# A change to a kernel

A Trainium2 kernel in raw Bass for eight cores. Each change is traced through the code before it is run; then its result is given, and at the end why.

## The inputs

From the reference program:

~~~python
kernel_name = 'mk_seq_postln_d1_jaxref_2048_4446af'
def setup_inputs(seed: int = 0):
    np.random.seed(seed)
    _w = jnp.asarray
    def _L0_attn_setup():
        import jax, jax.numpy as jnp
        import numpy as np
        import math
        NUM_HEADS = 16
        BASE = 10000.0
        def _rope_tables(T, head_size, dtype):
            half = head_size // 2
            thetas = BASE ** (-jnp.arange(half, dtype=jnp.float32) / half)
            ang = jnp.arange(T, dtype=jnp.float32)[:, None] * thetas[None, :]
            return (jnp.sin(ang).astype(dtype), jnp.cos(ang).astype(dtype))
        def _apply_rope(x, sin, cos):
            x1 = x[..., 0::2]
            x2 = x[..., 1::2]
            r1 = x1 * cos - x2 * sin
            r2 = x1 * sin + x2 * cos
            return jnp.stack([r1, r2], axis=-1).reshape(x.shape)
        key = jax.random.key(seed)
        ks = jax.random.split(key, 5)
        B, T, C = (4, 2048, 2048)
        return {'x': jax.random.normal(ks[0], (B, T, C), dtype=jnp.float32), 'w_qkv': jax.random.normal(ks[1], (3 * C, C), dtype=jnp.float32) * (1.0 / math.sqrt(C)), 'b_qkv': jax.random.normal(ks[2], (3 * C,), dtype=jnp.float32) * 0.02, 'w_out': jax.random.normal(ks[3], (C, C), dtype=jnp.float32) * (1.0 / math.sqrt(C)), 'b_out': jax.random.normal(ks[4], (C,), dtype=jnp.float32) * 0.02}
    _L0_attn_in = _L0_attn_setup()
    def _L0_ffn_setup():
        import jax, jax.numpy as jnp
        import numpy as np
        ZERO_POINT = 128.0
        def _dequant(wq, scale):
            return (wq.astype(jnp.float32) - ZERO_POINT) * scale[:, None]
        key = jax.random.key(seed)
        ks = jax.random.split(key, 7)
        H, I = (2048, 8192)
        B, S = (2, 2048)
        hidden_state = jax.random.normal(ks[0], (B, S, H), dtype=jnp.float32)
        gate_w = jax.random.randint(ks[1], (I, H), 0, 256, dtype=jnp.int32)
        up_w = jax.random.randint(ks[2], (I, H), 0, 256, dtype=jnp.int32)
        down_w = jax.random.randint(ks[3], (H, I), 0, 256, dtype=jnp.int32)
        gate_scale = jax.random.uniform(ks[4], (I,), dtype=jnp.float32) * 0.02
        up_scale = jax.random.uniform(ks[5], (I,), dtype=jnp.float32) * 0.02
        down_scale = jax.random.uniform(ks[6], (H,), dtype=jnp.float32) * 0.02
        return {'hidden_state': hidden_state, 'gate_w': gate_w, 'gate_scale': gate_scale, 'up_w': up_w, 'up_scale': up_scale, 'down_w': down_w, 'down_scale': down_scale}
    _L0_ffn_in = _L0_ffn_setup()
    _d = {
        "L0_attn_x": _L0_attn_in["x"],
        "L0_attn_w_qkv": _L0_attn_in["w_qkv"],
        "L0_attn_b_qkv": _L0_attn_in["b_qkv"],
        "L0_attn_w_out": _L0_attn_in["w_out"],
        "L0_attn_b_out": _L0_attn_in["b_out"],
        "L0_ffn_gate_w": _L0_ffn_in["gate_w"],
        "L0_ffn_gate_scale": _L0_ffn_in["gate_scale"],
        "L0_ffn_up_w": _L0_ffn_in["up_w"],
        "L0_ffn_up_scale": _L0_ffn_in["up_scale"],
        "L0_ffn_down_w": _L0_ffn_in["down_w"],
        "L0_ffn_down_scale": _L0_ffn_in["down_scale"],
    }
    _x0 = _d["L0_attn_x"]
    _d["L0_attn_x"] = jax.random.normal(jax.random.fold_in(jax.random.key(seed), 1), (4, 4096, 2048), dtype=_x0.dtype)
    del _x0
    return _d
~~~

## The kernel

This version passes the check below. Parts that the changes do not touch are left out, as marked.

~~~python
import math
import numpy as np
import ml_dtypes
from contextlib import ExitStack
import concourse.bass as bass
import concourse.mybir as mybir
from concourse.bass_utils import run_bass_kernel_spmd
F32 = mybir.dt.float32
BF16 = mybir.dt.bfloat16
I32 = mybir.dt.int32
AF = mybir.ActivationFunctionType
ALU = mybir.AluOpType
AXX = mybir.AxisListType.X
B, T, C, H, D, DH = 4, 4096, 2048, 16, 128, 64
II = 8192
NCORE = 8
NTOK = 2048
NSLOT = 16
# ... lines 19 to 24 stand in the diff
    xP = dt("xP", [2, 4, 128, 16 * 512], F32, kind="ExternalInput").ap()
    xown = dt("xown", [NTOK, C], F32, kind="ExternalInput").ap()
# ... lines 27 to 30 left out
    bq_r = dt("bq_r", [128, H], F32, kind="ExternalInput").ap()
    bk_r = dt("bk_r", [128, H], F32, kind="ExternalInput").ap()
# ... lines 33 to 40 left out
    cos_in = dt("cos_in", [128, T], F32, kind="ExternalInput").ap()
    sin_in = dt("sin_in", [128, T], F32, kind="ExternalInput").ap()
# ... lines 43 to 45 left out
    k_sp = dt("k_sp", [8, 2, 128, T], BF16, kind="Internal").ap()
    q_sp = dt("q_sp", [8, 2, 128, NTOK], BF16, kind="Internal").ap()
    v_sp = dt("v_sp", [H, 128, 32, 128], BF16, kind="Internal").ap()
    hcD = dt("hcD", [7, 2, 128, 32, 512], BF16, kind="Internal").ap()
    dcD = dt("dcD", [2, 7, 128, 32, 512], BF16, kind="Internal").ap()
# ... lines 51 to 54 left out
    def sem(name):
        return EO(nc.semaphore(name))
    def sb(es, name, shape, dtype):
        return es.enter_context(nc.sbuf_tensor(name, shape, dtype))
# ... lines 59 to 67 left out
    eps_sb = sb(eso, "eps_sb", [128, 1], F32)
# ... lines 69 to 71 left out
    with nc.Block() as block:
# ... lines 73 to 77 left out
        def const_sp(E):
            for dst, src in ((bqr_sb, bq_r), (bkr_sb, bk_r), (gsc_sb, gsc_in),
                             (usc_sb, usc_in)):
                E.dma_start(out=dst[:], in_=src).then_inc(c_sp, 16)
            E.wait_ge(c_sp, 64)
        def const_dve(E):
            E.memset(allones[:], 1.0)
            E.memset(eps_sb[:], EPS).then_inc(c_dve, 1)
            E.wait_ge(c_dve, 1)
# ... lines 87 to 112 stand in the diff
            jobs = [(m, 'k', m, 0, sub) for sub in range(2) for m in range(4)]
            load0, last_job = [], []
            for m, (kind, i, half) in enumerate(strips):
                nsub, nslot = (4, 2) if kind == 'v' else (2, 1)
                if m >= 4:
                    jobs += [(m, kind, i, half, sub) for sub in range(nsub)]
                load0.append(len(last_job))
                last = max(n for n in range(len(jobs)) if jobs[n][0] == m)
                last_job += [last] * nslot
            NL = len(last_job)
            own_rope = len([j for j in jobs if j[1] != 'v' and j[3] == 0])
            ropes = [sum(1 for j in jobs[:n] if j[1] != 'v') for n in range(len(jobs) + 1)]
            vals = [sum(1 for j in jobs[:n] if j[1] == 'v') for n in range(len(jobs) + 1)]
            def pool(E):
                def wload(l):
                    m = max(k for k in range(len(strips)) if load0[k] <= l)
                    kind, i, half = strips[m]
                    src = {'k': wkP, 'q': wqP, 'v': wvP}[kind]
                    r = i * 2 + l - load0[m] if kind == 'v' else i
                    if l >= 4:
                        E.wait_ge(proj, 2 * (last_job[l - 4] + 1))
                    E.dma_start(out=wr[l % 4][:], in_=src[r]).then_inc(w_in[l % 4], 16)
                def xload(half, g):
                    E.dma_start(out=xr[half][:, g].rearrange("p k c -> p (k c)"),
                                in_=xP[half, g]).then_inc(x_in[half][g], 16)
                wload(0)
                xload(0, 0)
                xload(0, 1)
                wload(1)
                wload(2)
                wload(3)
                xload(0, 2)
                xload(0, 3)
                for g in range(4):
                    xload(1, g)
                for l in range(4, NL):
                    wload(l)
            def sp(E):
# ... lines 151 to 160 stand in the diff
                    if kind == 'v' and sub == 0:
                        if nv >= 2:
                            E.wait_ge(vadd, 4 * (vals[n] - 4))
                        E.dma_start(out=bvs[nv % 2][:], in_=bv_bc_in[:, i * 512:(i + 1) * 512]
                                    ).then_inc(bv_in[nv % 2], 16)
# ... lines 166 to 171 stand in the diff
                        E.wait_ge(rope, 2 * ropes[n + 1])
                    t0 = half * 2048 + sub * 1024
                    if kind == 'v':
# ... lines 175 to 189 stand in the diff
                    if n >= 2 and jobs[n - 2][1] == 'v':
# ... lines 191 to 194 left out
                    if sub == 0:
# ... lines 196 to 208 left out
                    else:
                        w = wr[l % 4][:].rearrange("p (k s c) -> p k s c", k=16, s=2)
                        for side in range(2):
                            for g in range(2):
                                if m in (0, 19):
                                    E.wait_ge(x_in[half][sub * 2 + g], 16)
                                for k in range(16):
                                    q = side * 2 + g
                                    mm = E.matmul(p[:, q * 512:(q + 1) * 512],
                                                  w[:, k, side, :],
                                                  xr[half][:, sub * 2 + g, k, :],
                                                  start=(k == 0), stop=(k == 15))
                            mm.then_inc(proj, 1)
# ... lines 222 to 234 stand in the diff
                            E.tensor_tensor(
# ... lines 236 to 239 left out
                                ALU.add).then_inc(vadd, 1)
# ... lines 241 to 248 stand in the diff
                        E.wait_ge(proj, 2 * n + 1)
                        E.scalar_tensor_tensor(rt[0][:], p[:, 0:1024], b_sb[:, 2 * i:2 * i + 1],
                                               cosT[:, cs], ALU.add, ALU.mult).then_inc(mul, 1)
                        E.scalar_tensor_tensor(rt[1][:], p[:, 0:1024], b_sb[:, 2 * i:2 * i + 1],
                                               sinT[:, cs], ALU.add, ALU.mult).then_inc(mul, 1)
                        E.wait_ge(proj, 2 * n + 2)
                        E.scalar_tensor_tensor(rt[2][:], p[:, 1024:2048],
                                               b_sb[:, 2 * i + 1:2 * i + 2],
                                               sinT[:, cs], ALU.add, ALU.mult).then_inc(mul, 1)
                        E.scalar_tensor_tensor(rt[3][:], p[:, 1024:2048],
# ... lines 259 to 266 stand in the diff
                        E.wait_ge(mul, 4 * nr)
                        E.tensor_tensor(o[:, 1024:2048], rt[1][:], rt[3][:], ALU.add
                                        ).then_inc(rope, 1)
            with nc.Block() as block:
                block.gpsimd(pool)
                block.sync(sp)
                block.tensor(tensor)
                block.vector(vector)
# ... lines 275 to 280 stand in the diff
        nA11, A22, A12, nA21 = w[:, 0], w[:, 1], wraw[:, 1], wraw[:, 2]
        if n < 4:
# ... lines 283 to 286 left out
            dst, src, sg = ((nA11, wraw[:, 0], -1.0), (A22, wraw[:, 3], 1.0),
                            (A12, A12, 1.0), (nA21, nA21, -1.0))[n]
            E.tensor_scalar(dst, src, sg, -128.0 * sg, ALU.mult, ALU.add).then_inc(wprep, 1)
        else:
            if n == 4:
                E.wait_ge(wprep, 9 * q + 4)
            slot, a, c = ((2, A12, nA11), (3, A22, nA21), (4, nA11, A22),
                          (5, nA21, nA11), (6, A12, A22))[n - 4]
            E.tensor_tensor(w[:, slot], a, c, ALU.subtract).then_inc(wprep, 1)
# ... lines 296 to 299 left out
    wo_in = [sem(f"wo_in{i}") for i in range(4)]
# ... lines 301 to 309 stand in the diff
            rc = [sb(es, f"rc{i}", [128, 512], F32) for i in range(2)]
# ... lines 311 to 314 left out
            vf = [woT[:, 12 + i, :] for i in range(2)]
# ... lines 316 to 322 stand in the diff
            vf_out = [sem(f"vf_out{i}") for i in range(2)]
# ... lines 324 to 333 left out
            steps = [(h, band, jp) for h in range(H) for band in range(4)
                     for jp in range(4 + 4 * band)]
            NP, PER = len(steps), 40
            c0s = [max(0, jp - 4 * band) * 128 for h, band, jp in steps]
# ... lines 338 to 344 stand in the diff
            fill = [max(0, min(NF, NF * (cols[P + 1] - cols[FILL0]) // (cols[FILL1] - cols[FILL0])))
# ... lines 346 to 349 left out
            for P in range(NP + SLAG + 1):
# ... lines 351 to 353 left out
                if P >= SLAG and P - SLAG < NP and final[P - SLAG]:
# ... lines 355 to 357 left out
            def pool(E):
                def xload(j):
                    if j >= 2:
                        E.wait_ge(fproj, 4 * (j - 1))
                    E.dma_start(out=xf[j % 2].rearrange("p k c -> p (k c)"),
                                in_=xP[j // 4, j % 4]).then_inc(xf_in[j % 2], 16)
                E.wait_ge(wsum, 8)
                for i in range(2):
                    E.dma_start(out=wf[:, 8 * i:8 * i + 8].rearrange("p k c -> p (k c)"),
                                in_=wvP[6 + i]).then_inc(wf_in, 16)
                xload(0)
                xload(1)
                for j in range(8):
                    E.wait_ge(fadd, 4 * (j + 1))
                    b0 = 4 * j
                    E.dma_start(out=v_sp[12:16, :, b0:b0 + 4, :].rearrange(
                                    "h p b d -> p h (b d)"),
                                in_=vf[j % 2].rearrange("p (h c) -> p h c", h=4)
                                ).then_inc(vf_out[j % 2], 16)
                    if j + 2 < 8:
                        xload(j + 2)
                for i in range(2):
                    E.wait_ge(vf_out[i], 16 * 4)
                for i in range(4):
                    E.dma_start(out=woT[:, 4 * i:4 * i + 4, :].rearrange("p d c -> p (d c)"),
                                in_=woP[i]).then_inc(wo_in[i], 16)
# ... lines 384 to 405 stand in the diff
                def slot_free(e):
# ... lines 407 to 410 left out
                def scores(P):
                    h, band, jp = steps[P]
                    hb, c0, e = h % 2, c0s[P], step_slot[P]
                    if band == 0 and jp == 0:
                        E.wait_ge(kqv_in[hb], 80 * (h // 2 + 1))
                    slot_free(e)
                    for u in range(2):
                        kcol = u * 2048 + jp * 128
                        mm = E.matmul(sps[e % 2][:, u * 512 + c0:u * 512 + 512],
                                      Kh[hb][:, kcol:kcol + 128],
# ... lines 421 to 423 left out
                def weigh(P):
                    h, band, jp = steps[P]
                    hb, B, c0 = h % 2, band_of(P), c0s[P]
# ... lines 427 to 437 left out
                def sums(P):
                    B = band_of(P)
# ... lines 440 to 472 left out
            def scalar(E):
                scale = 1.0 / math.sqrt(D)
                for P in range(NP + SLAG + 1):
                    if P < NP:
                        c0, e = c0s[P], step_slot[P]
                        if P >= RING:
                            E.wait_ge(wsum, P - RING + 1)
                            E.wait_ge(accd, P - RING + 1)
# ... lines 481 to 485 left out
                    if P >= SLAG and P - SLAG < NP and final[P - SLAG]:
                        B = band_of(P - SLAG)
# ... lines 488 to 497 left out
            def vector(E):
# ... lines 499 to 510 left out
                for P in range(NP + NLAG + 1):
                    if P < NP:
# ... lines 513 to 519 left out
                        if jp == 0:
                            if B >= 2:
                                E.wait_ge(score, sum_slot[B - 2] + 1)
                            E.tensor_copy(acc[B % 2][:], pt[P % RING][:]).then_inc(accd, 1)
# ... lines 524 to 528 left out
                    if P >= NLAG and P - NLAG < NP and final[P - NLAG]:
                        h, band, jp = steps[P - NLAG]
                        B = band_of(P - NLAG)
                        E.wait_ge(recip, B + 1)
                        E.wait_ge(wsum, P - NLAG + 1)
# ... lines 534 to 546 left out
    def phase_outproj():
        es = ExitStack()
        with es:
# ... lines 550 to 554 left out
            mv2 = sb(es, "mv2", [128, 4], F32)
            sd1 = sb(es, "sd1", [128, 2], F32)
            rstd = sb(es, "rstd", [128, 2], F32)
            nmr = sb(es, "nmr", [128, 2], F32)
# ... lines 559 to 566 left out
            aggr = sem("aggr_o")
            sdev = sem("sdev_o")
            rcp = sem("rcp_o")
            shift = sem("shift_o")
            norm = sem("norm_o")
# ... lines 572 to 574 left out
            def sp(E):
                E.dma_start(out=bo_bc[:], in_=bo_bc_in).then_inc(b_in, 16)
                for tb in range(16):
                    if tb >= 2:
                        E.wait_ge(radd, 2 * (tb - 1))
                    E.dma_start(out=xot[tb % 2][:], in_=xown[tb * 128:(tb + 1) * 128, :]
                                ).then_inc(x_in[tb % 2], 16)
                    if tb:
                        E.wait_ge(norm, tb)
                        E.dma_start(out=y1tm_sp[tb - 1], in_=y1nst[(tb - 1) % 2][:]
                                    ).then_inc(y1_out[(tb - 1) % 2], 16)
                E.wait_ge(norm, 16)
                E.dma_start(out=y1tm_sp[15], in_=y1nst[1][:]).then_inc(y1_out[1], 16)
                E.wait_ge(y1_out[0], 128)
                E.wait_ge(y1_out[1], 128)
            def tensor(E):
                def transposes(tb):
                    E.wait_ge(norm, tb + 1)
# ... lines 593 to 616 left out
            def vector(E):
                E.wait_ge(b_in, 16)
                for tb in range(16):
                    tp = tb % 2
                    for fh in range(2):
# ... lines 622 to 624 left out
                        if tb >= 2:
                            E.wait_ge(norm, tb - 1)
# ... lines 627 to 637 left out
                    E.bn_aggr(mv2[:, tp * 2:tp * 2 + 2], bn6[:, tp * 24:(tp + 1) * 24]
                              ).then_inc(aggr, 1)
                    E.wait_ge(sdev, tb + 1)
                    E.reciprocal(rstd[:, tp:tp + 1], sd1[:, tp:tp + 1]).then_inc(rcp, 1)
                    E.wait_ge(rcp, tb + 1)
# ... lines 643 to 648 left out
            def scalar(E):
                def evacuate(tb):
                    for fg in range(2):
                        E.wait_ge(tposed, 2 * tb + fg + 1)
                        E.activation(avy[:, 8 * fg:8 * fg + 8, tb * 128:(tb + 1) * 128],
                                     ttp[fg][:].rearrange("p (a b) -> p a b", a=8),
                                     AF.Identity).then_inc(tev, 1)
                for tb in range(16):
                    tp = tb % 2
                    E.wait_ge(aggr, tb + 1)
                    E.activation(sd1[:, tp:tp + 1], mv2[:, tp * 2 + 1:tp * 2 + 2], AF.Sqrt,
                                 bias=eps_sb[:]).then_inc(sdev, 1)
# ... lines 661 to 664 left out
                    E.activation(y1nst[tp][:], y1f[tp][:], AF.Identity,
                                 bias=nmr[:, tp:tp + 1], scale=rstd[:, tp:tp + 1]
                                 ).then_inc(norm, 1)
                    evacuate(tb)
            def pool(E):
                E.dma_start(out=wraw[:].rearrange("p a k c -> p (a k c)"), in_=gwP[0]
                            ).then_inc(w_in_gu, 16)
                E.wait_ge(w_in_gu, 16)
# ... lines 673 to 684 left out
    def phase_gateup():
        es = ExitStack()
        with es:
# ... lines 688 to 708 left out
            prod_mm = sem("prod_mm")
# ... lines 710 to 716 left out
            hd_out = [sem(f"hd_out{i}") for i in range(2)]
            hs_out = sem("hs_out")
            dr_out = [sem(f"dr_out{i}") for i in range(2)]
            ds_out = sem("ds_out")
# ... lines 721 to 730 left out
            def pool(E):
                def wload(q):
                    if q:
                        E.wait_ge(wprep, 9 * q)
                    src = gwP if q % 2 == 0 else uwP
                    E.dma_start(out=wraw[:].rearrange("p a k c -> p (a k c)"),
                                in_=src[q // 2]).then_inc(w_in_gu, 16)
                def dload(d):
                    if d == 0:
                        E.wait_ge(ysm, 5)
                    elif d >= 2:
                        E.wait_ge(dprep, 5 * (d - 1))
                        E.wait_ge(dr_out[d % 2], 16 * (d // 2))
                    E.dma_start(out=draw[d % 2], in_=dwP[d].rearrange(
                        "p (k c) -> p k c", k=4)).then_inc(d_in[d % 2], 16)
                wload(1)
                dload(0)
                dload(1)
                for q in range(64):
                    if q + 2 < 64:
# ... lines 751 to 756 stand in the diff
                    if s == 0:
                        E.wait_ge(wprep, 9 * (q + 1))
                    for x, i in enumerate(PROD):
# ... lines 760 to 778 left out
                        mm.then_inc(prod_mm, 1)
            def scalar(E):
                def finish(G, n, quad, tile, ready):
                    j, s, row = G // 4, G % 2, quad // 2
                    E.wait_ge(ev_dve, 5 * G + ready)
                    if is_up(G):
# ... lines 785 to 789 left out
                        E.activation(us[:, quad, :], tile[:], AF.Identity,
                                     scale=usc_sb[:, j + 32 * row:j + 32 * row + 1]
                                     ).then_inc(act, 1)
                    else:
# ... lines 794 to 797 left out
                        E.activation(gs[:, s * 4 + quad, :], tile[:], AF.Silu,
                                     scale=gsc_sb[:, j + 32 * row:j + 32 * row + 1]
                                     ).then_inc(act, 1)
                for G in range(129):
                    b = G % 2
                    if G < 128:
# ... lines 804 to 806 left out
                        E.wait_ge(prod_mm, 7 * G + 1)
                        E.activation(c12[b][:], pm[b][0][:], AF.Identity
                                     ).then_inc(ev_act, 1)
                        E.wait_ge(prod_mm, 7 * G + 2)
# ... lines 811 to 818 left out
                    E.wait_ge(prod_mm, 7 * G + 5)
                    E.activation(c11[b][:], pm[b][0][:], AF.Identity).then_inc(ev_act, 1)
                    finish(G, 3, 3, c22[b], 4)
            def vector(E):
# ... lines 823 to 828 left out
                def dstep(d, n):
# ... lines 830 to 833 left out
                    else:
                        if n == 1:
                            E.wait_ge(dcen, d + 1)
                            if d:
                                E.wait_ge(ds_out, 16 * d)
# ... lines 839 to 843 left out
                def hidden(G, n):
                    u, s = up_no(G), G % 2
                    quad = (2, 1, 3, 0)[n - 1]
                    dst = {2: hx[1], 1: hx[0], 3: hd[s][:, 1], 0: hd[s][:, 0]}[quad]
# ... lines 848 to 850 left out
                    if n == 3 and u >= 2:
                        E.wait_ge(hd_out[s], 16 * (u // 2))
# ... lines 853 to 864 left out
                def comb(G, n):
                    b = G % 2
                    pa, pb, pc, pd = pm[b][2], pm[b][0], pm[b][3], pm[b][1]
                    if n == 1:
                        E.wait_ge(prod_mm, 7 * G + 3)
# ... lines 870 to 872 left out
                    elif n == 2:
                        E.wait_ge(prod_mm, 7 * G + 4)
# ... lines 875 to 877 left out
                    elif n == 3:
                        E.wait_ge(prod_mm, 7 * G + 6)
# ... lines 880 to 889 left out
                    else:
                        E.wait_ge(prod_mm, 7 * G + 7)
# ... lines 892 to 955 left out
            def sp(E):
                for G in range(129):
                    if G and is_up(G - 1):
                        u, j, s = up_no(G - 1), (G - 1) // 4, (G - 1) % 2
                        E.wait_ge(hid, 4 * u + 4)
                        E.dma_start(out=hcD[0:2, s, :, j, :].rearrange("i p c -> p i c"),
                                    in_=hd[s]).then_inc(hd_out[s], 16)
                        E.wait_ge(hsum, 5 * (u + 1))
                        E.dma_start(out=hcD[2:7, s, :, j, :].rearrange("i p c -> p i c"),
                                    in_=hs).then_inc(hs_out, 16)
                    if G < 128 and G % 2 == (1 if is_up(G) else 0):
                        d = G // 2
                        cs, kb = d // 32, d % 32
                        E.wait_ge(dprep, 5 * (d + 1))
                        E.dma_start(out=dcD[cs, 0:5, :, kb, :].rearrange("i p c -> p i c"),
                                    in_=dsum).then_inc(ds_out, 16)
                        E.dma_start(out=dcD[cs, 5:7, :, kb, :].rearrange("i p c -> p i c"),
                                    in_=draw[d % 2][:, 0::3]).then_inc(dr_out[d % 2], 16)
                for i in range(2):
                    E.wait_ge(hd_out[i], 16 * 32)
                    E.wait_ge(dr_out[i], 16 * 32)
                E.wait_ge(hs_out, 16 * 64)
                E.wait_ge(ds_out, 16 * 64)
            with nc.Block() as block:
                block.gpsimd(pool)
                block.sync(sp)
                block.tensor(tensor)
                block.vector(vector)
                block.scalar(scalar)
    phase_gateup()
    y1_es.close()
    HSLOT = {3: 0, 4: 1, 1: 2, 2: 3, 5: 4, 6: 5, 7: 6}
    DSLOT = {1: 0, 3: 1, 4: 2, 6: 3, 7: 4, 2: 5, 5: 6}
    DORD = (3, 5, 1, 2, 4, 6, 7)
    def phase_down():
        es = ExitStack()
        with es:
            wd = [sb(es, f"wd{i}", [128, 32, 512], BF16) for i in range(2)]
            hb = [sb(es, f"hb{i}", [128, 32, 512], BF16) for i in range(2)]
            o11 = sb(es, "o11", [128, 8, 512], F32)
# ... lines 996 to 1010 stand in the diff
            wd_in = [sem(f"wd_in{i}") for i in range(2)]
# ... lines 1012 to 1019 left out
            aggr = sem("aggr_d")
            sdev = sem("sdev_d")
            rcp = sem("rcp_d")
            shift = sem("shift_d")
# ... lines 1024 to 1030 stand in the diff
                    for x, i in enumerate(DORD):
                        for s in range(2):
# ... lines 1033 to 1039 left out
            def fin_tile(cs, i, s, b):
                half = 1 if i in (4, 6) else 0
                ch = cs * 2 + (1 if i in (5, 6) else 0)
                return s * 8 + half * 4 + b, ch
            def row_of(r):
                return ((r % 8) // 4) * 8 + (4 if r < 8 else 0) + r % 4
            def row_count(r):
                return 16 * (r // 2 + 1) if r < 8 else 64 + 32 * ((r - 8) // 2 + 1)
            def dve_done(n):
# ... lines 1049 to 1055 stand in the diff
                        E.wait_ge(tile_mm, 8 * (u - 1))
                    for k in range(0, 32, 8):
                        E.dma_start(out=wd[u % 2][:, k:k + 8, :],
                                    in_=dcD[cs, DSLOT[DORD[x]], :, k:k + 8, :]
                                    ).then_inc(wd_in[u % 2], 16)
                def hload(v):
                    x, s = (v // 2) % 7, v % 2
                    if v >= 2:
                        E.wait_ge(tile_mm, 4 * (v - 1))
                    for k in range(0, 32, 8):
# ... lines 1066 to 1071 stand in the diff
                        E.dma_start(out=y2row[r % 2][:, ca:cb], in_=y2_sp[tb][:, ca:cb]
                                    ).then_inc(y2_in[r % 2], 16)
                def rload(f):
                    cs, r = f // 32, f % 32
                    i, s, b = (5, 4, 6, 7)[r // 8], (r % 8) // 4, r % 4
                    tb, ch = fin_tile(cs, i, s, b)
                    if f >= 2:
# ... lines 1079 to 1092 stand in the diff
                for n, cs, x, i, s, b in tiles():
                    if final(i):
# ... lines 1095 to 1107 left out
                        if f >= 48:
                            r = f - 48
# ... lines 1110 to 1138 stand in the diff
                    if n < 4:
# ... lines 1140 to 1145 left out
                    if n >= 8:
                        if ((n - 8) // 8) % 7 == 0:
                            E.wait_ge(ev_act, ((n - 8) // 56) * 8 + (n - 8) % 8 + 1)
# ... lines 1149 to 1156 stand in the diff
                    t = s * 4 + b
                    if i == 3:
# ... lines 1159 to 1161 left out
                        E.activation(oxx[:, t, :], pm[n % 8][:], AF.Identity)
                        E.activation(o22[:, t, :], pm[n % 8][:], AF.Identity
                                     ).then_inc(ev_act, 1)
# ... lines 1165 to 1180 stand in the diff
                    t = s * 4 + b
                    p = pm[n % 8][:]
                    q11, q22, qxx = o11[:, t, :], o22[:, t, :], oxx[:, t, :]
# ... lines 1184 to 1220 left out
                    if f >= 48:
                        r = f - 48
                        if r >= 2:
                            E.wait_ge(norm, 2 * (r - 1))
                        yb = y2row[r % 2][:, ch * 512:(ch + 1) * 512]
# ... lines 1226 to 1231 left out
                    E.bn_stats(bnacc[:, tb * 24 + ch * 6:tb * 24 + ch * 6 + 6], yb
                               ).then_inc(stat, 1)
# ... lines 1234 to 1248 stand in the diff
                block.scalar(scalar)
# ... lines 1250 to 1254 left out
def _host_tables(par):
# ... lines 1256 to 1262 left out
    cos, sin = np.cos(ang).astype(np.float32).T, np.sin(ang).astype(np.float32).T
    cosT = np.ascontiguousarray(np.concatenate([cos, cos], axis=0))
    sinT = np.ascontiguousarray(np.concatenate([sin, sin], axis=0))
# ... lines 1266 to 1270 left out
def kernel(L0_attn_x, L0_attn_w_qkv, L0_attn_b_qkv, L0_attn_w_out, L0_attn_b_out,
# ... lines 1272 to 1317 left out
    for c in range(NCORE):
        b, par = c // 2, c % 2
        cosT, sinT, mask, rows, order = tabs[par]
# ... lines 1321 to 1338 left out
~~~

## The check

Each version is built for the chip and then run in the instruction-level simulator with its race detector on. The run must end, and the outputs must be finite and agree with the reference within bounds. A version can fail by a data race, a semaphore race, a deadlock, NaN or inf, wrong values, a read of memory that it has not written, or a refusal by the build. The simulator fills memory that was never written with NaN and refuses most reads of bytes that still belong to an earlier tile.

## Change 1, to the kernel above

~~~diff
--- before.py
+++ after.py
@@ -19,6 +19,7 @@
 NEG = -1.0e9
 EPS = 1.0e-5
 WTOP = 198 * 1024
+KTOP = 185984
 def build_program():
     nc = bass.Bass("TRN2", target_bir_lowering=False)
     dt = nc.dram_tensor
@@ -87,26 +88,43 @@
         block.gpsimd(const_pool)
         block.sync(const_sp)
         block.vector(const_dve)
+    Kh = [nc.alloc_sbuf_tensor_at(f"Kh{i}", [128, T], BF16, offset=KTOP + i * 8192)
+          for i in range(2)]
+    Vh = [nc.alloc_sbuf_tensor_at(f"Vh{i}", [128, 32, 128], BF16, offset=KTOP + (2 + i) * 8192)
+          for i in range(2)]
+    Qh = [nc.alloc_sbuf_tensor_at(f"Qh{i}", [128, NTOK], BF16,
+                                  offset=KTOP + 4 * 8192 + i * 4096) for i in range(2)]
+    kqv_in = [sem(f"kqv_in{i}") for i in range(2)]
+    def load_kq(E, h):
+        hb, i, r = h % 2, h // 2, (h % 2) * 64
+        for u in range(2):
+            E.dma_start(out=Kh[hb][u * 64:(u + 1) * 64, :],
+                        in_=k_sp[i, u, r:r + 64, :]).then_inc(kqv_in[hb], 16)
+            E.dma_start(out=Qh[hb][u * 64:(u + 1) * 64, :],
+                        in_=q_sp[i, u, r:r + 64, :]).then_inc(kqv_in[hb], 16)
+    def load_v(E, h):
+        E.dma_start(out=Vh[h % 2][:], in_=v_sp[h]).then_inc(kqv_in[h % 2], 16)
     def phase_qkv():
         es = ExitStack()
         with es:
-            xr = [sb(es, f"xr{i}", [128, 4, 16, 512], BF16) for i in range(2)]
+            xr1 = sb(es, "xr1", [128, 4, 16, 512], BF16)
             cosT = sb(es, "cosT", [128, 2048], F32)
             sinT = sb(es, "sinT", [128, 2048], F32)
             wr = [sb(es, f"wr{i}", [128, 4096], BF16) for i in range(4)]
             rt = [sb(es, f"rt{i}", [128, 1024], BF16) for i in range(4)]
-            ost = [sb(es, f"ost{i}", [128, 2048], BF16) for i in range(2)]
+            ost = [sb(es, f"ost{i}", [128, 2048], BF16) for i in range(4)]
             bvs = [sb(es, f"bvs{i}", [128, 512], F32) for i in range(2)]
+            xr = [sb(es, "xr0", [128, 4, 16, 512], BF16), xr1]
             pj = [ps(es, f"pj{i}", [128, 2048], F32) for i in range(2)]
             x_in = [[sem(f"x_in{h}{g}") for g in range(4)] for h in range(2)]
             w_in = [sem(f"w_in{i}") for i in range(4)]
-            tab_in = sem("tab_in")
+            tab_in = [sem(f"tab_in{i}") for i in range(2)]
             bv_in = [sem(f"bv_in{i}") for i in range(2)]
             proj = sem("proj")
             mul = sem("mul")
             rope = sem("rope")
             vadd = sem("vadd")
-            st_out = [sem(f"st_out{i}") for i in range(2)]
+            st_out = [sem(f"st_out{i}") for i in range(4)]
             strips = [(kind, i, half) for half, kind, cnt in
                       ((0, 'k', 8), (0, 'q', 8), (0, 'v', 3), (1, 'k', 8), (1, 'v', 3))
                       for i in range(cnt)]
@@ -151,10 +169,11 @@
                 def tabs(half):
                     if half:
                         E.wait_ge(rope, 2 * own_rope)
-                    E.dma_start(out=cosT[:], in_=cos_in[:, half * 2048:(half + 1) * 2048]
-                                ).then_inc(tab_in, 16)
-                    E.dma_start(out=sinT[:], in_=sin_in[:, half * 2048:(half + 1) * 2048]
-                                ).then_inc(tab_in, 16)
+                    for c in range(2):
+                        t0 = half * 2048 + c * 1024
+                        for dst, src in ((cosT, cos_in), (sinT, sin_in)):
+                            E.dma_start(out=dst[:, c * 1024:(c + 1) * 1024],
+                                        in_=src[:, t0:t0 + 1024]).then_inc(tab_in[c], 16)
                 nv = 0
                 tabs(0)
                 for n, (m, kind, i, half, sub) in enumerate(jobs):
@@ -166,6 +185,11 @@
                         nv += 1
                     if kind == 'v' and half == 0 and i == 0 and sub == 1:
                         tabs(1)
+                    if n == len(jobs) - 4:
+                        for c in range(4):
+                            E.wait_ge(st_out[c], 16 * (n // 4))
+                        load_kq(E, 0)
+                        load_v(E, 0)
                     if kind == 'v':
                         E.wait_ge(vadd, 4 * vals[n + 1])
                     else:
@@ -175,15 +199,15 @@
                         b0 = half * 16 + sub * 4
                         E.dma_start(out=v_sp[4 * i:4 * i + 4, :, b0:b0 + 4, :].rearrange(
                                         "h p b d -> p h (b d)"),
-                                    in_=ost[n % 2][:].rearrange("p (h c) -> p h c", h=4)
-                                    ).then_inc(st_out[n % 2], 16)
+                                    in_=ost[n % 4][:].rearrange("p (h c) -> p h c", h=4)
+                                    ).then_inc(st_out[n % 4], 16)
                     else:
                         dst = k_sp if kind == 'k' else q_sp
                         E.dma_start(out=dst[i, :, :, t0:t0 + 1024].rearrange("r p t -> p r t"),
-                                    in_=ost[n % 2][:].rearrange("p (r t) -> p r t", r=2)
-                                    ).then_inc(st_out[n % 2], 16)
-                for i in range(2):
-                    E.wait_ge(st_out[i], 16 * (len(jobs) // 2))
+                                    in_=ost[n % 4][:].rearrange("p (r t) -> p r t", r=2)
+                                    ).then_inc(st_out[n % 4], 16)
+                for i in range(4):
+                    E.wait_ge(st_out[i], 16 * (len(jobs) // 4))
             def tensor(E):
                 for n, (m, kind, i, half, sub) in enumerate(jobs):
                     p = pj[n % 2]
@@ -222,13 +246,13 @@
             def vector(E):
                 nr = nv = 0
                 for n, (m, kind, i, half, sub) in enumerate(jobs):
-                    p, o = pj[n % 2], ost[n % 2]
+                    p, o = pj[n % 2], ost[n % 4]
                     if kind == 'v':
                         if sub == 0:
                             E.wait_ge(bv_in[nv % 2], 16 * (nv // 2 + 1))
                             nv += 1
-                        if n >= 2:
-                            E.wait_ge(st_out[n % 2], 16 * (n // 2))
+                        if n >= 4:
+                            E.wait_ge(st_out[n % 4], 16 * (n // 4))
                         ov = o[:].rearrange("p (h b d) -> p b h d", h=4, b=4)
                         for blk in range(4):
                             E.wait_ge(proj, 2 * n + 1 + blk // 2)
@@ -241,8 +265,8 @@
                     else:
                         b_sb = bkr_sb if kind == 'k' else bqr_sb
                         cs = slice(sub * 1024, (sub + 1) * 1024)
-                        if nr in (0, own_rope):
-                            E.wait_ge(tab_in, 32 if nr == 0 else 64)
+                        if (nr < own_rope) == (half == 0) and m in (0, 19):
+                            E.wait_ge(tab_in[sub], 32 * (half + 1))
                         if nr:
                             E.wait_ge(rope, 2 * nr)
                         nr += 1
@@ -259,8 +283,8 @@
                                                b_sb[:, 2 * i + 1:2 * i + 2],
                                                cosT[:, cs], ALU.add, ALU.mult
                                                ).then_inc(mul, 1)
-                        if n >= 2:
-                            E.wait_ge(st_out[n % 2], 16 * (n // 2))
+                        if n >= 4:
+                            E.wait_ge(st_out[n % 4], 16 * (n // 4))
                         E.wait_ge(mul, 4 * nr - 1)
                         E.tensor_tensor(o[:, 0:1024], rt[0][:], rt[2][:], ALU.subtract
                                         ).then_inc(rope, 1)
@@ -275,6 +299,9 @@
     phase_qkv()
     wraw = nc.alloc_sbuf_tensor_at("wraw", [128, 4, 8, 128], BF16, offset=WTOP)
     wc0 = nc.alloc_sbuf_tensor_at("wc0", [128, 7, 8, 128], BF16, offset=WTOP + 8192)
+    wd_head = nc.alloc_sbuf_tensor_at("wd_head", [128, 8, 512], BF16, offset=WTOP)
+    hb_head = nc.alloc_sbuf_tensor_at("hb_head", [128, 8, 512], BF16, offset=WTOP + 8192)
+    first_in = sem("first_in")
     w_in_gu = sem("w_in_gu")
     wprep = sem("wprep")
     def wstep(E, w, q, n, busy):
@@ -301,9 +328,6 @@
     def phase_attn():
         es = ExitStack()
         with es:
-            Kh = [sb(es, f"Kh{i}", [128, T], BF16) for i in range(2)]
-            Qh = [sb(es, f"Qh{i}", [128, NTOK], BF16) for i in range(2)]
-            Vh = [sb(es, f"Vh{i}", [128, 32, 128], BF16) for i in range(2)]
             pt = [sb(es, f"pt{i}", [128, 2, 512], BF16) for i in range(6)]
             acc = [sb(es, f"acc{i}", [128, 2, 512], BF16) for i in range(2)]
             lnt = sb(es, "lnt", [128, 512], F32)
@@ -316,7 +340,6 @@
             sps = [ps(es, f"sps{i}", [128, 1024], F32) for i in range(2)]
             avp = [ps(es, f"avp{i}", [128, 512], F32) for i in range(2)]
             fps = [ps(es, f"fps{i}", [128, 512], F32) for i in range(2)]
-            kqv_in = [sem(f"kqv_in{i}") for i in range(2)]
             wf_in = sem("wf_in")
             bvf_in = sem("bvf_in")
             xf_in = [sem(f"xf_in{i}") for i in range(2)]
@@ -338,7 +361,7 @@
             diag = [jp >= 4 * band for h, band, jp in steps]
             final = [jp == 3 + 4 * band for h, band, jp in steps]
             ndiag = [sum(diag[:P]) for P in range(NP + 1)]
-            LAG, SLAG, NLAG, RING = 2, 3, 5, 6
+            LAG, SLAG, NLAG, RING = 3, 4, 6, 6
             FILL0, FILL1 = 3 * PER // 2, 11 * PER
             cols = [sum(512 - c for c in c0s[:P]) for P in range(NP + 1)]
             NF = 8 * 64
@@ -384,22 +407,17 @@
                 for i in range(4):
                     E.wait_ge(wo_in[i], 16)
             def sp(E):
-                for h in range(H):
-                    hb, i, r = h % 2, h // 2, (h % 2) * 64
+                for h in range(1, H):
                     if h == 2:
                         E.dma_start(out=bvf[:], in_=bv_bc_in[:, 3 * 512:4 * 512]
                                     ).then_inc(bvf_in, 16)
                     if h >= 2:
                         E.wait_ge(wsum, PER * (h - 1))
-                    for u in range(2):
-                        E.dma_start(out=Kh[hb][u * 64:(u + 1) * 64, :],
-                                    in_=k_sp[i, u, r:r + 64, :]).then_inc(kqv_in[hb], 16)
-                        E.dma_start(out=Qh[hb][u * 64:(u + 1) * 64, :],
-                                    in_=q_sp[i, u, r:r + 64, :]).then_inc(kqv_in[hb], 16)
+                    load_kq(E, h)
                     if h == 12:
                         E.wait_ge(vf_out[0], 64)
                         E.wait_ge(vf_out[1], 64)
-                    E.dma_start(out=Vh[hb][:], in_=v_sp[h]).then_inc(kqv_in[hb], 16)
+                    load_v(E, h)
                 for hb in range(2):
                     E.wait_ge(kqv_in[hb], 80 * 8)
             def tensor(E):
@@ -751,6 +769,13 @@
                         wload(q + 2)
                     if q + 2 < 64:
                         dload(q + 2)
+                E.wait_ge(wprep, 9 * 64)
+                E.wait_ge(prod_mm, 14 * 63)
+                E.wait_ge(ds_out, 16 * 32)
+                E.wait_ge(hd_out[0], 16 * 16)
+                E.dma_start(out=wd_head[:], in_=dcD[0, 1, :, 0:8, :]).then_inc(first_in, 16)
+                E.dma_start(out=hb_head[:], in_=hcD[0, 0, :, 0:8, :]).then_inc(first_in, 16)
+                E.wait_ge(first_in, 32)
             def tensor(E):
                 for G in range(128):
                     q, s, b = G // 2, G % 2, G % 2
@@ -996,15 +1021,16 @@
             o22 = sb(es, "o22", [128, 8, 512], F32)
             oxx = sb(es, "oxx", [128, 8, 512], F32)
             y1t = [sb(es, f"y1t{i}", [128, 512], BF16) for i in range(2)]
-            dsbc = sb(es, "dsbc_sb", [128, 1024], F32)
             y2row = [sb(es, f"y2row{i}", [128, C], BF16) for i in range(2)]
+            outst = sb(es, "outst", [128, 4, 512], F32)
             yfb = [sb(es, f"yfb{i}", [128, 512], BF16) for i in range(2)]
             bnacc = sb(es, "bnacc", [128, 16 * 24], F32)
-            mv2 = sb(es, "mv2b", [128, 2], F32)
-            sd1 = sb(es, "sd1b", [128, 1], F32)
-            rstd = sb(es, "rstdb", [128, 1], F32)
-            nmr = sb(es, "nmrb", [128, 1], F32)
-            outst = [sb(es, f"outst{i}", [128, 1024], F32) for i in range(2)]
+            dsbc = sb(es, "dsbc_sb", [128, 1024], F32)
+            mv2 = [sb(es, f"mv2b{i}", [128, 2], F32) for i in range(2)]
+            sd1 = [sb(es, f"sd1b{i}", [128, 1], F32) for i in range(2)]
+            rstd = [sb(es, f"rstdb{i}", [128, 1], F32) for i in range(2)]
+            nmr = [sb(es, f"nmrb{i}", [128, 1], F32) for i in range(2)]
+            rowbuf = [oxx[:, 0:4], oxx[:, 4:8], outst[:]]
             pm = [ps(es, f"pd{i}", [128, 512], F32) for i in range(8)]
             ds_in = sem("ds_in")
             head_in = [sem(f"head_in{i}") for i in range(8)]
@@ -1024,7 +1050,7 @@
             norm = sem("norm_d")
             y2_out = [sem(f"y2_out{i}") for i in range(2)]
             y2_in = [sem(f"y2_in{i}") for i in range(2)]
-            o_out = [sem(f"o_out{i}") for i in range(2)]
+            o_out = [[sem(f"o_out{i}_{k}") for k in range(2)] for i in range(3)]
             def tiles():
                 n = 0
                 for cs in range(2):
@@ -1049,7 +1075,7 @@
                 x = (n // 8) % 7
                 return (n // 56) * 48 + sum(8 for y in range(x) if y) + \
                     (n % 8 + 1 if x else 0)
-            def sp(E):
+            def pool(E):
                 def wload(u):
                     cs, x = u // 7, u % 7
                     if u >= 2:
@@ -1066,6 +1092,19 @@
                         E.dma_start(out=hb[v % 2][:, k:k + 8, :],
                                     in_=hcD[HSLOT[DORD[x]], s, :, k:k + 8, :]
                                     ).then_inc(h_in[v % 2], 16)
+                for p in range(2, 8):
+                    k = slice(4 * p, 4 * p + 4)
+                    E.dma_start(out=wd[0][:, k, :], in_=dcD[0, DSLOT[DORD[0]], :, k, :]
+                                ).then_inc(head_in[p], 16)
+                    E.dma_start(out=hb[0][:, k, :], in_=hcD[HSLOT[DORD[0]], 0, :, k, :]
+                                ).then_inc(head_in[p], 16)
+                hload(1)
+                wload(1)
+                for v in range(26):
+                    hload(v + 2)
+                    if v % 2 and v // 2 + 2 < 14:
+                        wload(v // 2 + 2)
+            def sp(E):
                 def rowload(r):
                     tb = row_of(r)
                     for ca, cb in ((0, 1536),) if r < 8 else ((0, 1024), (1536, 2048)):
@@ -1079,14 +1118,6 @@
                         E.wait_ge(res, f - 1)
                     E.dma_start(out=y1t[f % 2][:], in_=y1tm_sp[tb][:, ch * 512:(ch + 1) * 512]
                                 ).then_inc(y1_in[f % 2], 16)
-                for p in range(8):
-                    k = slice(4 * p, 4 * p + 4)
-                    E.dma_start(out=wd[0][:, k, :], in_=dcD[0, DSLOT[DORD[0]], :, k, :]
-                                ).then_inc(head_in[p], 16)
-                    E.dma_start(out=hb[0][:, k, :], in_=hcD[HSLOT[DORD[0]], 0, :, k, :]
-                                ).then_inc(head_in[p], 16)
-                hload(1)
-                wload(1)
                 E.dma_start(out=dsbc[:], in_=dsbc_in[:, 0:1024]).then_inc(ds_in, 16)
                 rload(0)
                 rload(1)
@@ -1110,29 +1141,29 @@
                             for half in range(2):
                                 E.wait_ge(norm, 2 * r + half + 1)
                                 E.dma_start(out=out[tb * 128:(tb + 1) * 128,
-                                                    half * 1024:(half + 1) * 1024],
-                                            in_=outst[half][:]).then_inc(o_out[half], 16)
+                                                    half * 1024:(half + 1) * 1024].rearrange(
+                                                        "p (a c) -> p a c", a=2),
+                                            in_=rowbuf[r % 3][:, 2 * half:2 * half + 2]
+                                            ).then_inc(o_out[r % 3][half], 16)
                             if r + 2 < 16:
                                 rowload(r + 2)
                     if n == 56:
                         E.wait_ge(scl, 32)
                         E.dma_start(out=dsbc[:], in_=dsbc_in[:, 1024:2048]).then_inc(ds_in, 16)
-                    if b == 3:
-                        v = n // 4
-                        if v + 2 < 28:
-                            hload(v + 2)
-                        if s == 1 and n // 8 + 2 < 14:
-                            wload(n // 8 + 2)
-                E.wait_ge(o_out[0], 256)
-                E.wait_ge(o_out[1], 256)
+                for i in range(3):
+                    for half in range(2):
+                        E.wait_ge(o_out[i][half], 16 * ((18 - i) // 3))
             def tensor(E):
+                E.wait_ge(first_in, 32)
                 for p in range(8):
-                    E.wait_ge(head_in[p], 32)
+                    if p >= 2:
+                        E.wait_ge(head_in[p], 32)
                     for n in range(4):
                         for k in range(4 * p, 4 * p + 4):
+                            hk, wk = (hb_head, wd_head) if p < 2 else (hb[0], wd[0])
                             mm = E.matmul(pm[n][:],
-                                          hb[0][:, k, n * 128:(n + 1) * 128],
-                                          wd[0][:, k, :], start=(k == 0), stop=(k == 31))
+                                          hk[:, k, n * 128:(n + 1) * 128],
+                                          wk[:, k, :], start=(k == 0), stop=(k == 31))
                         if p == 7:
                             mm.then_inc(tile_mm, 1)
                 for n, cs, x, i, s, b in tiles():
@@ -1149,8 +1180,9 @@
                         else:
                             E.wait_ge(ev_dve, dve_done(n - 8))
                     for k in range(32):
+                        wk = wd_head if u == 0 and k < 8 else wd[u % 2]
                         mm = E.matmul(pm[n % 8][:], hb[v % 2][:, k, b * 128:(b + 1) * 128],
-                                      wd[u % 2][:, k, :], start=(k == 0), stop=(k == 31))
+                                      wk[:, k, :], start=(k == 0), stop=(k == 31))
                     mm.then_inc(tile_mm, 1)
             def scalar(E):
                 for n, cs, x, i, s, b in tiles():
@@ -1165,16 +1197,18 @@
                     if cs == 1 and i in (6, 7):
                         r = fin_no(cs, i, s, b) - 48
                         E.wait_ge(aggr, r + 1)
-                        E.activation(sd1[:], mv2[:, 1:2], AF.Sqrt, bias=eps_sb[:]
+                        c = r % 2
+                        E.activation(sd1[c][:], mv2[c][:, 1:2], AF.Sqrt, bias=eps_sb[:]
                                      ).then_inc(sdev, 1)
-                        E.wait_ge(y2_in[r % 2], row_count(r))
+                        E.wait_ge(y2_in[c], row_count(r))
                         E.wait_ge(shift, r + 1)
                         for half in range(2):
-                            if r:
-                                E.wait_ge(o_out[half], 16 * r)
-                            E.activation(outst[half][:],
-                                         y2row[r % 2][:, half * 1024:(half + 1) * 1024],
-                                         AF.Identity, bias=nmr[:], scale=rstd[:]
+                            if r >= 3:
+                                E.wait_ge(o_out[r % 3][half], 16 * (r // 3))
+                            E.activation(rowbuf[r % 3][:, 2 * half:2 * half + 2],
+                                         y2row[c][:, half * 1024:(half + 1) * 1024].rearrange(
+                                             "p (a c) -> p a c", a=2),
+                                         AF.Identity, bias=nmr[c][:], scale=rstd[c][:]
                                          ).then_inc(norm, 1)
             def vector(E):
                 for n, cs, x, i, s, b in tiles():
@@ -1234,15 +1268,17 @@
                     if cs == 1 and i in (6, 7):
                         r = f - 48
                         E.wait_ge(stat, f + 1)
-                        if r:
-                            E.wait_ge(norm, 2 * r)
-                        E.bn_aggr(mv2[:], bnacc[:, tb * 24:(tb + 1) * 24]).then_inc(aggr, 1)
+                        c = r % 2
+                        if r >= 2:
+                            E.wait_ge(norm, 2 * (r - 1))
+                        E.bn_aggr(mv2[c][:], bnacc[:, tb * 24:(tb + 1) * 24]).then_inc(aggr, 1)
                         E.wait_ge(sdev, r + 1)
-                        E.reciprocal(rstd[:], sd1[:]).then_inc(rcp, 1)
+                        E.reciprocal(rstd[c][:], sd1[c][:]).then_inc(rcp, 1)
                         E.wait_ge(rcp, r + 1)
-                        E.tensor_scalar(nmr[:], mv2[:, 0:1], rstd[:], -1.0,
+                        E.tensor_scalar(nmr[c][:], mv2[c][:, 0:1], rstd[c][:], -1.0,
                                         ALU.mult, ALU.mult).then_inc(shift, 1)
             with nc.Block() as block:
+                block.gpsimd(pool)
                 block.sync(sp)
                 block.tensor(tensor)
                 block.vector(vector)
~~~

### Trace

1. Hunks in order.
- `KTOP = 185984`. `Kh`, `Vh` and `Qh` go to fixed offsets from `KTOP`; `kqv_in`, `load_kq` and `load_v` move to program level.
- `phase_qkv`: `xr0` is allocated last, `ost` and `st_out` become four deep, `tab_in` is split per column half, and head 0 is loaded at `n == len(jobs) - 4`.
- `wd_head` and `hb_head` are fixed at `WTOP` and `WTOP + 8192`, with semaphore `first_in`.
- `phase_attn`: local K/Q/V removed, lags 3, 4, 6, SP loop from head 1.
- `phase_gateup` pool: two head loads at its end.
- `phase_down`: `dsbc` is placed after `bnacc`, `outst` is one tile, the statistics are doubled, three `rowbuf`s alias `oxx` and `outst`, the weight loads move to the pool queue, and PE reads the heads.

2. Fixed K/Q/V tiles. `Kh` covers 185984 to 202368, `Vh` 202368 to 218752, `Qh` 218752 to 226944. The Trainium skill gives 224 KiB = 229376 active bytes per partition, and `wc0` already ended at 202752 + 8192 + 14336 = 225280. The new end is inside the active range.

3. Does the early head 0 load hit live qkv data? Stack bytes before `xr0`: `xr1` 65536, tables 16384, `wr` 32768, `rt` 8192, `ost` 16384, `bvs` 4096, total 143360. With a small base of constants only `xr0` (65536 bytes) reaches past 185984. `xr0` is half 0, read by jobs before the half 1 strips. Jobs: 16 + 16 + 12 + 16 + 12 = 72, so n = 68. SP waits for `st_out[c]` at 16 * 17 = 272 on all four, so jobs 0 to 67 are stored; each store followed its rope or vadd, hence its matmuls. `v_sp[0]` needs only i = 0 strips, whose last job is 63. Closed by those four waits.

4. Four-deep `ost`. Job 4 waits 16 on `st_out[0]`, job 71 waits 16 * 17 on `st_out[3]`; the final wait is 16 * 18 each. Slots and counts agree.

5. `tab_in[c]`: two DMAs of 16 per half. m = 0 waits 32 for sub 0 and then sub 1; strip 19 is 8 + 8 + 3, the first half 1 key strip, and waits 64. The half 1 load waits for `rope` at `2 * own_rope`, so no reader of the old tables is left. Closes.

6. Attention. Head 0 adds 80 to `kqv_in[0]` before the SP loop and heads 2, 4 and onward add 80 each; 80 * 8 at the end agrees. `load_kq` for h >= 2 keeps the `wsum` wait. Lags: ScalarE at P wants `accd` and `wsum` at P - 5. `accd` P - 5 is made in VectorE iteration P - 6, and normalisation there looks back six more steps, to a reciprocal that ScalarE gives four steps after its band's final. For a four-step band, weigh of the band after next comes at P + 8, later than normalisation at P + 6. No cycle appears in the printed lines; the `slot_free` body is left out.

7. Gate-up tail. `wd_head` (202752 to 210944) overlays `wraw`; `wprep` at 576 ends every read of `wraw`. `hb_head` (210944 to 219136) overlays `wc0`; `prod_mm` at 14 * 63 = 882 covers q = 0 to 62, so the last even q is done. Sources: the first `DORD` entry is 3, giving `DSLOT[3]` = 1 and `HSLOT[3]` = 0, matching `dcD[0, 1]` and `hcD[0, 0]`. `ds_out` at 512 covers the 32 blocks of cs = 0, and `hd_out[0]` at 256 covers 16 blocks, more than the eight read. The load itself is sound.

8. Are the heads' bytes kept until PE has read them? They are read in the next phase: `hk, wk = (hb_head, wd_head) if p < 2`, and again for n = 4 to 7 by `wk = wd_head if u == 0 and k < 8`. So 202752 to 210944 must stay untouched through the first eight tiles. The `phase_down` stack, by its allocations: `wd` 65536, `hb` 65536, `o11`, `o22`, `oxx` 49152, total 180224; `y1t` 2048 makes 182272; `y2row` 8192 makes 190464; `outst` 8192 makes 198656; `yfb` 2048 makes 200704; `bnacc` 1536 makes 202240; `dsbc` 4096 makes 206336. To each comes the base of constants (`allones`, `eps_sb`, the bias and scale tiles), which is not negative.

9. So `dsbc` occupies base + 202240 to base + 206336. Even at base zero, 202752 to 206336 lies inside `wd_head`; with a base of about 1 KiB all of `dsbc` does, and the tail of `bnacc` too. Could the allocator instead steer around the fixed tiles? The passing code's down phase totals the same 206336 and more beside a permanent `wraw` at 202752, so overlap with a fixed tile is tolerated, and the `xr0` placement in step 3 counts on the same.

10. Is the write of `dsbc` held back? SP in `phase_down` opens with `E.dma_start(out=dsbc[:], in_=dsbc_in[:, 0:1024]).then_inc(ds_in, 16)`, with no wait before it in the printed body. In the old order it followed the weight loads on this queue, but no head lay under it. Up to its first four tiles PE waits only for `first_in` at 32, which gate-up already gave, and for `head_in`. Nothing orders the DMA into `dsbc` with the matmuls reading `wd_head[:, 0:8]`: neither engine waits on the other there. The two run at once at the start of the block, and the n = 4 to 7 reads come later still. The access is unordered on any schedule.

11. Remaining places. `dsbc` is rewritten at n == 56 after `scl` 32, as before. `rowbuf[2]` is `outst`, clear of the heads unless the base exceeds 4096. `o_out` ends at 16 * 6, 16 * 5, 16 * 5 for 16 rows in three slots: 6, 5, 5, agreeing. `norm` at 2 * (r - 1) guards the two-deep statistics. Whether `oxx` is free when `rowbuf[0]` is first written at i = 6 rests on left-out lines. The `hload` and `wload` order on the pool queue keeps its `tile_mm` waits, and PE never waits on loads queued behind its own progress.

12. Weighing. The qkv reuse of `xr0` is closed by the `st_out` waits and the gate-up tail by its four waits. The `dsbc` DMA over bytes of `wd_head` that PE still reads is open, and it comes before any output. Wrong scale bytes in the matmul would give wrong values as well, but the race detector sees the unordered write and read first. The forecast is a data race in `phase_down`.

Verdict before the run: it fails with a data race (chance of passing: 5 in 100).

### Result

The version passed the check. It also gave the right result on a Trainium2 chip.

## Why change 1 passed

A near version read memory that it had not written, or went out of bounds:

~~~text
RuntimeError: Attempt to read data for sbuf tensor wd0 (id: 79) accessed memory that's potentially conflicting with
  - avy (line 59, 
~~~

From that version to this one:

~~~diff
--- before.py
+++ after.py
@@ -1181,6 +1181,7 @@
                             E.wait_ge(ev_dve, dve_done(n - 8))
                     for k in range(32):
+                        wk = wd_head if u == 0 and k < 8 else wd[u % 2]
                         mm = E.matmul(pm[n % 8][:], hb[v % 2][:, k, b * 128:(b + 1) * 128],
-                                      wd[u % 2][:, k, :], start=(k == 0), stop=(k == 31))
+                                      wk[:, k, :], start=(k == 0), stop=(k == 31))
                     mm.then_inc(tile_mm, 1)
             def scalar(E):
~~~

The place most likely to break is the split of the first weight block. The pool queue now fills only `for p in range(2, 8)`, k 8 to 31 of `wd[0]`; k 0 to 7 exist only in `wd_head`. Tiles n = 0 to 3 take them by `hk, wk = (hb_head, wd_head) if p < 2`, and tiles 4 to 7, still u = 0, by `wk = wd_head if u == 0 and k < 8 else wd[u % 2]`. The near version lacks that second selection: its matmuls read `wd[0][:, 0:8]`, which nothing had written, and the message names `wd0` over bytes left by `avy`.

The heads must also stay intact. The likely reason they do is that stack tiles start above a 16 KiB scratch at the bottom. The Trainium skill states the 16 KiB but not where it lies. Four constant tiles alone (`bqr_sb`, `bkr_sb`, `gsc_sb`, `usc_sb`) need at least 640 bytes, so on that reading the base is at least 17024 and `dsbc` starts at 219264 or later, past the end of `hb_head` at 219136. In the old order, with 17024 beneath it, `dsbc` at 199296 to 203392 would have overlapped `wd_head` (not run). The rule is from the code and message: every k read must be written under the name that reads it.

The trace in hindsight. Steps 8 to 10 went wrong, and step 12 repeats their overlap as the one open access. Step 8 set the base by the constants alone ("which is not negative"), and step 9 placed `dsbc` inside `wd_head` "even at base zero". That the stack begins at zero was never checked, although the skill's size table reserves 16 KiB and fixed tiles already ran to 225280. The sum 206336 is right, but with 17024 beneath it `dsbc` covers 219264 to 223360. The move of `dsbc` behind `bnacc` was a sign: it is the tile in that stretch that SP writes with no wait.

Step 10's unordered write therefore meets no head bytes. Step 11's condition, that `outst` is clear of the heads "unless the base exceeds 4096", is right, but the base does exceed it: with 17024 beneath it `outst` covers 207488 to 215680, across both heads. It is safe because `rowbuf` is written only under `cs == 1`, behind ScalarE's waits for `tile_mm` and `aggr`, which cover the u = 0 reads. Step 8 did quote the `wk` line, but treated it only as a reader to protect and never asked who writes `wd[0]` k 0 to 7.

To carry over. When a load is split between a new head tile and the old one, list every matmul that reads the unfilled slice. When fixed offsets meet stack tiles, settle where the stack starts, reserved scratch included, before calling an overlap.
